# A change to a kernel

A Trainium2 kernel in raw Bass. Each change is traced through the code before it is run; then its result is given, and at the end why.

## The inputs

The reference program's inputs, by name, type and shape:

~~~text
L0_attn_x: float32 [8, 256, 128]
L0_attn_norm_w: float32 [128]
L0_attn_in_proj_w: float32 [772, 128]
L0_attn_conv_w: float32 [256, 4]
L0_attn_conv_b: float32 [256]
L0_attn_A_log: float32 [4]
L0_attn_D: float32 [4]
L0_attn_dt_bias: float32 [4]
L0_attn_out_proj_w: float32 [128, 256]
L0_ffn_norm_gamma: float32 [128]
L0_ffn_slot_norm_gamma: float32 [128]
L0_ffn_slot_embeds: float32 [8, 64, 128]
L0_ffn_w1: float32 [8, 128, 512]
L0_ffn_b1: float32 [8, 512]
L0_ffn_w2: float32 [8, 512, 128]
L0_ffn_b2: float32 [8, 128]
L0_c: float32 [8, 128]
L0_wmod: float32 [128, 768]
~~~

## The kernel

This version passes the check below. Parts that the changes do not touch are left out, as marked.

~~~python
import concourse.bass as bass
from concourse import mybir
from contextlib import ExitStack
def kernel_body(
    nc: bass.Bass,
    x: bass.AP,
    norm_w: bass.AP,
    in_proj_w: bass.AP,
    conv_w: bass.AP,
    conv_b: bass.AP,
    A_log: bass.AP,
    D: bass.AP,
# ... lines 13 to 24 left out
):
# ... lines 26 to 29 left out
    B, L, DM = x.shape
    H = A_log.shape[0]
    DI = out_proj_w.shape[1]
    HD = DI // H
    TAPS = conv_w.shape[1]
    E, S, _ = slot_embeds.shape
    HID = w1.shape[2]
    P = 128
    CT = DI // P
    NT = L // P
    SL = E * S
    MT = SL // P
    HC = HID // P
    BP = 2
    TP = BP * NT
    W = BP * L
# ... lines 46 to 53 stand in the diff
    ctx = ExitStack()
    with ctx:
        def sb(name, shape, dt=fp32):
            return ctx.enter_context(nc.sbuf_tensor(name, shape, dt))
        per_pass = {}
        def sem(name, count=1):
            per_pass[name] = count
            return name, [ctx.enter_context(nc.semaphore(f"{name}_{j}")) for j in range(2)]
        def wait(eng, s, j, it, k=None):
            name, sems = s
            n = per_pass[name]
            eng.wait_ge(sems[j], it * n + (n if k is None else k))
        def wait_before(eng, s, j, it):
            name, sems = s
            if it:
                eng.wait_ge(sems[j], it * per_pass[name])
        ident = sb("ident", [P, P])
        ident_b = sb("ident_b", [P, P], bf16)
        neg_ident = sb("neg_ident", [P, P], bf16)
# ... lines 73 to 79 stand in the diff
        wmod_sb = as_loaded[:, ROW_BLOCKS * P:(ROW_BLOCKS + 6) * P]
        se_nat = as_loaded[:, (ROW_BLOCKS + 6) * P:(ROW_BLOCKS + 6 + MT) * P].rearrange("p (n d) -> p n d", n=MT)
        wo_nat = as_loaded[:, (ROW_BLOCKS + 6 + MT) * P:(ROW_BLOCKS + 6 + MT + CT) * P]
        se_sq = as_loaded[:, (ROW_BLOCKS + 6 + MT + CT) * P:(ROW_BLOCKS + 7 + MT + CT) * P]
        spare = as_loaded[:, (ROW_BLOCKS + 7 + MT + CT) * P:(ROW_BLOCKS + 7 + MT + 2 * CT + 2 * BP * CT) * P]
        spare = spare.rearrange("p (n k d) -> p n k d", k=CT, d=P)
# ... lines 86 to 92 stand in the diff
        snT = sb("snT", [P, SL])
        convw = sb("convw", [P, CT, TAPS])
        d_col = sb("d_col", [P, CT])
        blk = sb("blk", [P, 2, H])
        dtb_row = sb("dtb_row", [P, H])
# ... lines 98 to 100 left out
        RCB = RB2 + E
        RNW = RCB + CT
        RG, RSG = RNW + 1, RNW + 2
        VR = RSG + 1
        vec_nat = sb("vec_nat", [VR, P])
        vecT = sb("vecT", [P, VR])
        c_nat = sb("c_nat", [B, P])
        cT = sb("cT", [P, B])
# ... lines 109 to 119 stand in the diff
        bst = two("bst", [P, TP, 6])
        mv = two("mv", [P, TP, 2])
# ... lines 122 to 126 left out
        xntok = two("xntok", [P, TP, P])
        xnT = two("xnT", [P, W])
# ... lines 129 to 141 stand in the diff
        rshift = two("rshift", [P, NT], bf16)
        cshift = two("cshift", [P, MT], bf16)
        rcs = two("rcs", [P, MT])
# ... lines 145 to 152 stand in the diff
            for n in ("s_c", "s_vec", "s_wmod", "s_wmod_b", "s_w", "s_dt", "s_wo", "s_se", "s_small")]
        s_pool = ctx.enter_context(nc.semaphore("s_pool"))
# ... lines 155 to 161 stand in the diff
        mods_in = sem("mods_in", 16 * BP)
        var_done = sem("var_done")
        root_done = sem("root_done", 2)
        h_done = sem("h_done", TP)
        ms_done = sem("ms_done")
        basis_done = sem("basis_done", 2)
        xn_done = sem("xn_done")
# ... lines 169 to 180 stand in the diff
        cum_ps = sem("cum_ps")
        parts_done = sem("parts_done")
        parts_ps = sem("parts_ps")
        ksm_done = sem("ksm_done")
# ... lines 185 to 190 stand in the diff
        seg_done = sem("seg_done", 6)
        m_done = sem("m_done", 6)
# ... lines 193 to 197 left out
        h2_done = sem("h2_done", TP)
# ... lines 199 to 214 left out
        slotsT_done = sem("slotsT_done", 2)
# ... lines 216 to 227 left out
        s_rows_bc = ctx.enter_context(nc.semaphore("s_rows_bc"))
        eo_sum = ctx.enter_context(nc.semaphore("eo_sum"))
        eo_ps = ctx.enter_context(nc.semaphore("eo_ps"))
        eo_done = ctx.enter_context(nc.semaphore("eo_done"))
# ... lines 232 to 234 left out
        rden_done = ctx.enter_context(nc.semaphore("rden_done"))
# ... lines 236 to 238 left out
        EARLY = B - BP
        VV, NABS, EDT, U, U2, PP, DTH, WD = range(8)
# ... lines 241 to 247 stand in the diff
        ACT_TANH = 1
        ACT_WIN = ACT_TANH + 2
# ... lines 250 to 255 left out
        def pipeline(eng, visits, once=()):
            todo = sorted([(turns[j + 2 * it], n, j, it) for n, (turns, _) in enumerate(visits)
                           for it in range(PASSES) for j in range(2)]
                          + [(turn, n, None, None) for n, (turn, _) in enumerate(once)])
            for _, n, j, it in todo:
                if j is None:
                    once[n][1]()
                    continue
                visits[n][1](j, it)
        def of_batch(bi):
            return slice(bi * NT, (bi + 1) * NT)
        def tile_cols(t, n=P):
            return slice(t * n, t * n + n)
        block = ctx.enter_context(nc.Block())
        @block.sync
        def _(sp):
# ... lines 272 to 351 left out
            for j in range(2):
                wait(sp, y_sent, j, B // 2 - 1)
        @block.gpsimd
        def _(pool):
            nc.gpsimd.memset(ones_sq[:, :], 1.0).then_inc(s_pool, 1)
            pool.wait_ge(s_pool, 1)
            nc.gpsimd.affine_select(out=ident[:, :], in_=ones_sq[:, :], compare_op=ALU.is_equal, fill=0.0, base=0,
                                    pattern=[[1, P]], channel_multiplier=-1).then_inc(s_pool, 1)
# ... lines 360 to 378 stand in the diff
                pool.wait_ge(s_act0, ACT_SE)
# ... lines 380 to 385 stand in the diff
                    nc.gpsimd.tensor_scalar(root[j][:, tiles], src(j)[:, tiles],
                                            (LN_EPS, RMS_EPS, NORM_FLOOR ** 2 / DM)[kind], None,
                                            ALU.max if kind == 2 else ALU.add).then_inc(pool_own[1][j], 1)
                    wait(pool, pool_own, j, it, at)
                    nc.gpsimd.tensor_tensor(root[j][:, tiles], root[j][:, tiles], neg_half[:, tiles], ALU.pow
                                            ).then_inc(ready[1][j], 1)
                return visit
            def var_root(bi):
                return inverse_root(0, var2_done, POOL_VAR + bi, var_root_done, variances, bi + 1, of_batch(bi))
            def ms_root(bi):
                return inverse_root(2, ms2_done, POOL_MS + bi, ms_root_done, mean_squares, bi + 1, of_batch(bi))
            def add_basis(j, it):
# ... lines 398 to 409 left out
            def gate_weights(j, it):
# ... lines 411 to 417 left out
            def softplus(j, it):
# ... lines 419 to 436 left out
                nc.gpsimd.tensor_tensor(d[:, PP, :], d[:, PP, :], d[:, U4, :], ALU.mult).then_inc(pool_own[1][j], 1)
                wait(pool, pool_own, j, it, POOL_DT + 7)
                nc.gpsimd.tensor_tensor(d[:, PP, :], d[:, PP, :], d[:, DTH, :], ALU.add).then_inc(pool_own[1][j], 1)
                wait(pool, pool_own, j, it, POOL_DT + 8)
                nc.gpsimd.tensor_tensor(d[:, PP, :], d[:, PP, :], d[:, U, :], ALU.mult).then_inc(pool_own[1][j], 1)
                wait(pool, pool_own, j, it, POOL_DT + 9)
                nc.gpsimd.tensor_tensor(d[:, DTH, :], d[:, PP, :], d[:, VV, :], ALU.add).then_inc(pool_own[1][j], 1)
                if it == 0:
                    pool.wait_ge(s_act0, ACT_SMALL)
                wait(pool, pool_own, j, it, POOL_DT + 10)
                nc.gpsimd.tensor_tensor(d[:, WD, :].rearrange("p (t h) -> p t h", h=H),
                                        d[:, DTH, :].rearrange("p (t h) -> p t h", h=H),
                                        expA_t[:, :].unsqueeze(1).broadcast_to((P, TP, H)), ALU.mult
                                        ).then_inc(w_done[1][j], 1)
# ... lines 451 to 459 stand in the diff
        @block.tensor
        def _(pe):
            def mm(o, lhsT, rhs, start=True, stop=True):
                return nc.tensor.matmul(o, lhsT, rhs, start=start, stop=stop)
            pe.wait_ge(s_pool, POOL_IDENT)
            pe.wait_ge(s_c, 16)
            nc.tensor.transpose(bank[0][:, P:P + B], c_nat[:, :], ident[0:B, 0:B]).then_inc(s_pe0, 1)
            pe.wait_ge(s_wmod, 16)
            pe.wait_ge(s_dve0, DVE_CS)
            pe.wait_ge(s_pool, POOL_IDENT_B)
            one = ident_b[:, 0:1]
            def first_mods(j):
# ... lines 472 to 476 left out
                nc.tensor.matmul(o[:, :, 1, :], one.broadcast_to((P, P)), one.unsqueeze(1).broadcast_to((P, BP, P)),
# ... lines 478 to 487 stand in the diff
                pe.wait_ge(s_wmod_b, 16)
                mm(bank[7][0:B, 0:3 * P], cs[:, :], wmod_sb[:, 0:3 * P], stop=False)
                mm(bank[7][0:B, P:2 * P], one.broadcast_to((P, B)), one.broadcast_to((P, P)), start=False)
                mm(bank[4][0:B, 0:3 * P], cs[:, :], wmod_sb[:, 3 * P:6 * P], stop=False)
                mm(bank[4][0:B, P:2 * P], one.broadcast_to((P, B)), one.broadcast_to((P, P)), start=False
                   ).then_inc(s_pe0, 1)
            def t_wo():
# ... lines 495 to 498 left out
                q.then_inc(s_pe0, 1)
            def t_slot_embeds():
                pe.wait_ge(s_act0, ACT_SE_UNIT)
# ... lines 502 to 505 left out
            def t_xn(j, it):
                wait(pe, xn_done, j, it)
                wait_before(pe, comb_done, j, it)
                if j == 1 and it == 0:
                    pe.wait_ge(s_act0, ACT_WO)
# ... lines 511 to 514 left out
                def visit(j, it):
                    wait(pe, xn2_done, j, it, bi + 1)
                    for n in range(NT):
                        q = nc.tensor.transpose(bank[4 * j + bi][:, L + n * P:L + (n + 1) * P],
                                                xn2tok[j][:, bi * NT + n, 0:P], ident[:, :])
                    q.then_inc(xn2T_ps[1][j], 1)
                return visit
            def project1(j, it):
                b0, b1, b2, b3 = bank[4 * j:4 * j + 4]
# ... lines 524 to 556 stand in the diff
                o4 = o[:, 0:TP * H].rearrange("p (b n h) -> p b n h", b=BP, n=NT)
                mm(o4[:, :, 1, :], ones_sq[:, :], w4[:, :, 0, :], start=False).then_inc(cum_ps[1][j], 1)
            def part_rows(j, it):
                wait(pe, parts_done, j, it)
                o = bank[4 * j + 2][:, :].bitcast(bf16)
                for t in range(TP):
                    q = nc.tensor.transpose(o[:, tile_cols(t)], Q[j][:, t, :], ident_b[:, :])
# ... lines 564 to 570 stand in the diff
                            t = bi * NT + n
                            q = nc.tensor.transpose(bank[4 * j + bi][:, tile_cols(n * CT + k)],
                                                    xhT[j][:, k, tile_cols(t)], ident[:, :])
                    q.then_inc(xht_ps[1][j], 1)
            def segment(f):
                def visit(j, it):
                    bi, g = divmod(f, 3)
                    o = bank[4 * j + 2 + f % 2]
                    if f == 0:
# ... lines 580 to 598 stand in the diff
                    wait(pe, dtx_done, j, it, bi + 1)
                    if it == 0:
                        pe.wait_ge(s_act0, ACT_SMALL)
# ... lines 602 to 605 left out
                    wait(pe, m_done, j, it, 3 * bi + 3)
# ... lines 607 to 689 left out
            def t_slots(bi):
                def visit(j, it):
                    wait(pe, slots_done, j, it, bi + 1)
                    wait(pe, comb_done, j, it, 2 * bi + 2)
                    for m in range(MT):
# ... lines 695 to 702 stand in the diff
                      ((30, 36, 90, 96), project_out(0)), ((35, 38, 95, 98), y_of(1)),
# ... lines 704 to 710 left out
            def early_hidden():
                wait(pe, slotsT_done, 0, PASSES - 1)
                wait(pe, slotsT_done, 1, 0)
# ... lines 714 to 769 left out
        def _(act):
            A = nc.scalar.activation
# ... lines 772 to 786 left out
            def rsm_rows(j):
                act.wait_ge(s_pool, POOL_ALL)
                return A(rsm[j][:, :, :], blk[:, 1, :].unsqueeze(2).broadcast_to((P, H, W)), ACT.Copy)
            rsm_rows(0)
            def slot_squares():
                act.wait_ge(s_se, 16)
                for m in range(MT):
                    A(se_sq[:, :], se_nat[:, m, :], ACT.Square, scale=float(DM) ** -0.5,
                      accum_out=se_ss[:, m:m + 1]).then_inc(s_act0, 1)
                    act.wait_ge(s_act0, ACT_SE - MT + m + 1)
            def scale_win():
                act.wait_ge(s_dve0, DVE_VEC)
# ... lines 799 to 805 stand in the diff
                    q = A(se_nat[:, m, :], se_nat[:, m, :], ACT.Identity, scale=se_r[:, m:m + 1])
                q.then_inc(s_act0, 1)
            def copy_wo():
                act.wait_ge(s_pe0, PE_WO)
                A(woT[:, :, :], bank[7][:, 0:CT * P].rearrange("p (k d) -> p k d", k=CT), ACT.Copy).then_inc(s_act0, 1)
            def copy_sn():
                act.wait_ge(s_dve0, DVE_G)
                act.wait_ge(s_pe0, PE_SE)
                A(snT[:, :], bank[4][:, :], ACT.Identity, scale=g_all[:, :]).then_inc(s_act0, 1)
            def small_rows():
                act.wait_ge(s_small, N_SMALL)
# ... lines 817 to 828 left out
            def mean_squares1(j, it):
                squares(j, it, xntok[j], range(TP), h_done).then_inc(ms_done[1][j], 1)
            def mean_squares2(bi):
                def visit(j, it):
                    squares(j, it, xn2tok[j], range(bi * NT, (bi + 1) * NT), h2_done).then_inc(ms2_done[1][j], 1)
                return visit
            def copy_xnT(j, it):
                wait(act, xnT_ps, j, it)
                A(xnT[j][:, :], bank[4 * j + 3][:, :], ACT.Copy).then_inc(xnT_done[1][j], 1)
            def copy_xn2T(bi):
                def visit(j, it):
                    wait(act, xn2T_ps, j, it, bi + 1)
                    A(xn2T[j][:, bi * L:(bi + 1) * L], bank[4 * j + bi][:, L:2 * L], ACT.Copy
                      ).then_inc(xn2T_done[1][j], 1)
                return visit
            def first_tap(j, it):
# ... lines 845 to 863 stand in the diff
                    wait(act, conv_done, j, it, k + 1)
                    A(xhT[j][:, k, :], xcT[j][:, k, :], ACT.Silu).then_inc(silu_done[1][j], 1)
                return visit
# ... lines 867 to 874 stand in the diff
            def decay(f):
                def visit(j, it):
                    wait(act, seg_ps, j, it, f + 1)
                    if f >= 3:
                        wait(act, m_done, j, it, f - 2)
                    A(seg_e[j][:, f % 3, :], bank[4 * j + 2 + f % 2][:, :], ACT.Exp).then_inc(seg_done[1][j], 1)
                return visit
            def copy_logits(bi):
                def visit(j, it):
                    for n in range(NT):
                        wait(act, lt_ps, j, it, 2 * bi + n + 1)
                        A(lt_sb[j][:, n, :], bank[4 * j + (2, 0)[bi] + n][:, :], ACT.Copy).then_inc(lt_done[1][j], 1)
                return visit
            def exps(bi):
                def visit(j, it):
                    for n in range(NT):
                        wait(act, shift_ps, j, it, 4 * bi + n + 1)
                        A(e_disp[j][:, n, :], bank[4 * j + (2, 0)[bi] + n][:, :], ACT.Exp).then_inc(disp_done[1][j], 1)
                    for m2 in range(2):
                        wait(act, shift_ps, j, it, 4 * bi + NT + m2 + 1)
                        A(combT[:, mods(j, it, bi), 2 * m2:2 * m2 + 2, :].rearrange("p b m t -> p (b m t)"),
                          bank[4 * j + (0, 2)[bi] + m2][:, :], ACT.Exp).then_inc(comb_done[1][j], 1)
                return visit
            def copy_slotsT(bi):
                def visit(j, it):
                    wait(act, slotsT_ps, j, it, bi + 1)
                    A(slotsT[:, :, mods(j, it, bi), :].rearrange("p e b s -> p e (b s)"),
# ... lines 902 to 911 stand in the diff
                      ((44, 48, 97, 102), copy_xn2T(0)), ((45, 49, 99, 103), copy_logits(0)),
# ... lines 913 to 915 left out
            pipeline(act, visits, once=[(1, scale_win), (2, slot_squares), (4, unit_slots), (5, small_rows),
                                        (10, copy_wo), (11, copy_sn), (13, lambda: rsm_rows(1).then_inc(s_act0, 1))])
# ... lines 918 to 928 left out
        def _(dve):
            V = nc.vector
# ... lines 931 to 943 left out
            def step(j, it, q, own=own_rest):
                name, sems = own
                done[j][name] = done[j][name] % per_pass[name] + 1
                q.then_inc(sems[j], 1)
                wait(dve, own, j, it, done[j][name])
# ... lines 949 to 965 left out
                def visit(j, it):
                    statistics_of(j, it, 1, range(bi * NT, (bi + 1) * NT), own_rest, var2_done)
                    wait(dve, var2_done, j, it, bi + 1)
                    wait(dve, mods_in, j, it)
                    centre(j, it, 1, [bi], own_rest)
                return visit
            def vectors():
# ... lines 973 to 983 left out
            def rows_of_mods():
                dve.wait_ge(s_pe0, PE_ROWS)
                for g, o in ((0, bank[7]), (1, bank[4])):
                    q = V.tensor_copy(mod_rows[:, 3 * g:3 * g + 3, :], o[0:B, 0:3 * P].rearrange("b (m d) -> b m d", m=3))
                step0(q)
# ... lines 989 to 997 stand in the diff
                return mods_bc[j][:, bi, m, :]
# ... lines 999 to 1021 left out
                def visit(j, it):
                    wait(dve, var_root_done, j, it, bi + 1)
                    modulation(j, it, 1, [bi], h2_done)
                return visit
            def unit1(j, it):
                wait(dve, root_done, j, it, 2)
                V.tensor_tensor(xntok[j][:, :, :], hh[j][:, :, :], root[j][:, :].unsqueeze(2).broadcast_to((P, TP, P)),
                                ALU.mult).then_inc(xn_done[1][j], 1)
            def unit2(bi):
                def visit(j, it):
                    wait(dve, ms_root_done, j, it, bi + 1)
                    V.tensor_tensor(xn2tok[j][:, of_batch(bi), 0:P], hh[j][:, of_batch(bi), :],
                                    root[j][:, of_batch(bi)].unsqueeze(2).broadcast_to((P, NT, P)), ALU.mult
# ... lines 1035 to 1045 stand in the diff
                wait(dve, edt_done, j, it)
                d = dv[j]
                yield V.tensor_scalar(d[:, U, :], d[:, EDT, :], 2.0, None, ALU.add)
# ... lines 1049 to 1055 stand in the diff
                        q = V.scalar_tensor_tensor(acc[:, :, back:L], src[:, :, 0:L - back],
                                                   convw[:, k, TAPS - 1 - back:TAPS - back],
# ... lines 1058 to 1060 left out
                    q.then_inc(conv_done[1][j], 1)
                    yield None
            def conv_and_softplus(j, it):
                name, sems = own_rest
                chains, last = [conv_steps(j, it), softplus_steps(j, it)], [0, 0]
                while any(chains):
                    for n in range(2):
# ... lines 1068 to 1077 left out
                        if q is not None:
                            done[j][name] = done[j][name] % per_pass[name] + 1
# ... lines 1080 to 1085 stand in the diff
                def part(i):
                    return Q[j][:, :, PART_ROW + i * H:PART_ROW + (i + 1) * H]
# ... lines 1088 to 1091 left out
                V.tensor_copy(part(2), r).then_inc(parts_done[1][j], 1)
            def dt_times_x(j, it):
                for bi in range(BP):
                    wait(dve, xht_ps, j, it, bi + 1)
                    V.tensor_tensor(
                        dtx[j][:, bi * NT:(bi + 1) * NT, :].rearrange("p t (h d) -> p (t h) d", h=H),
                        bank[4 * j + bi][:, :].rearrange("p (g d) -> p g d", d=HD),
                        dv[j][:, DTH, bi * NT * H:(bi + 1) * NT * H].unsqueeze(2).broadcast_to((P, NT * H, HD)),
                        ALU.mult).then_inc(dtx_done[1][j], 1)
# ... lines 1101 to 1117 stand in the diff
                    wait(dve, y_ps, j, it, bi + 1)
                    v = (slice(None), slice(None), slice(bi * L, (bi + 1) * L))
                    V.tensor_tensor(xhT[j][v], bank[4 * j + bi][:, :].rearrange("p (k t) -> p k t", k=CT), zsT[j][v],
                                    ALU.mult).then_inc(yg_done[1][j], 1)
                return visit
            def x1(bi):
                def visit(j, it):
                    wait(dve, basis_done, j, it, 1)
                    wait(dve, o_ps, j, it, bi + 1)
                    step(j, it, V.tensor_tensor(x1_tile(j, it, bi * NT, NT),
                                                bank[4 * j + bi][:, 0:L].rearrange("p (t d) -> p t d", t=NT),
                                                basis[j][:, of_batch(bi), :], ALU.add))
                return visit
            def token_max(bi):
                def visit(j, it):
                    for n in range(NT):
                        wait(dve, lt_done, j, it, 2 * bi + n + 1)
                        with nc.allow_low_precision("the shift of a softmax"):
                            q = V.reduce_max(rshift[j][:, n:n + 1], lt_sb[j][:, n, :], AX.X)
                    q.then_inc(rshift_done[1][j], 1)
                return visit
            def slot_max(bi):
                def visit(j, it):
                    for m2 in range(2):
                        wait(dve, ls_ps, j, it, 2 * bi + m2 + 1)
                        with nc.allow_low_precision("the shift of a softmax"):
                            q = V.reduce_max(cshift[j][:, 2 * m2:2 * m2 + 2],
                                             bank[4 * j + (0, 2)[bi] + m2][:, :].rearrange("p (m t) -> p m t", m=2), AX.X)
                    q.then_inc(cshift_done[1][j], 1)
# ... lines 1147 to 1159 left out
            visits = [((0, 4, 52, 57), statistics1), ((1, 6.5, 54, 59), centre1), ((2, 8, 58, 61), modulate1),
# ... lines 1161 to 1166 left out
                      ((40, 46, 100, 106), statistics2(1)), ((43, 48, 103, 108), modulate2(1)),
                      ((44, 50, 104, 109), unit2(0)), ((47, 53, 107, 111), unit2(1)),
# ... lines 1169 to 1175 stand in the diff
                    dve.wait_ge(eo_ps, 2 * it + g + 1)
                    o = eo[:, 4 * g:4 * g + 4, it, 0:P]
                    V.tensor_tensor(o, bank[4 + 2 * (it % 2) + g][:, :].rearrange("p (b d) -> p b d", d=P),
                                    b2_bc[:, it, :].unsqueeze(1).broadcast_to((P, 4, P)), ALU.add).then_inc(eo_sum, 1)
                    dve.wait_ge(eo_sum, 2 * it + g + 1)
                    V.tensor_tensor(o, o, gate_bc[:, 4 * g:4 * g + 4, :], ALU.mult).then_inc(eo_done, 1)
            for it in range(B // 2):
                for j in range(2):
                    for n in range(NT):
# ... lines 1185 to 1187 left out
                        V.reciprocal(rden[j][:, n:n + 1], ps[:, P:P + 1]).then_inc(rden_done, 1)
# ... lines 1189 to 1210 left out
~~~

## The check

Each version is built for the chip and then run in the instruction-level simulator with its race detector on. The run must end, and the outputs must be finite and agree with the reference within bounds. A version can fail by a data race, a semaphore race, a deadlock, NaN or inf, wrong values, a read of memory that it has not written, or a refusal by the build. The simulator fills memory that was never written with NaN and refuses most reads of bytes that still belong to an earlier tile. The race detector takes semaphore waits and drains, with what follows from them, as order. Queue order serves between TensorE's matmuls and transposes, except in the row-tile case below; on another engine it does not order a compute instruction's write after an earlier compute instruction's read, whatever the distance. It also counts as data races, when nothing orders them, two engines on one PSUM bank and 32-partition quadrant, reads included; two matmuls from different row tiles of one tiling mode into one bank and quadrant; and two Pool instructions in which different Q7 cores both read or both write the same 16 partitions, the cores being counted from each operand's start partition. A wait on an engine's compute instruction covers its earlier compute instructions. Most reads of SBUF or PSUM bytes last written under another tensor's name are refused, padding included.

## Change 1, to the kernel above

~~~diff
--- before.py
+++ after.py
@@ -46,8 +46,11 @@
     LN_EPS, RMS_EPS, NORM_FLOOR = 1e-5, 1e-6, 1e-12
     ROWS = in_proj_w.shape[0]
     ROW_BLOCKS = ROWS // P
-    Z0, X0, B0, C0 = 0, DI, 2 * DI, 2 * DI + P
+    B_BLOCK, C_BLOCK = 2 * DI // P, 2 * DI // P + 1
     DT0 = 2 * DI + 2 * P
+    Z0, X0, U0 = 0, DI, 2 * DI
+    GB = P + H
+    GW = L + H + GB
     ATANH = [1.0, 0.3333333366026371, 0.19999853165964765, 0.14296178997154504, 0.10853287900394966,
              0.1161216461223146]
     PART_ROW = 32
@@ -73,7 +76,6 @@
         ones_sq = sb("ones_sq", [P, P])
         neg_half = sb("neg_half", [P, TP])
         causal = sb("causal", [P, P])
-        future = sb("future", [P, P], bf16)
         eo = sb("eo", [P, B, MT, P + 1])
         as_loaded = eo[:, :, :, :].rearrange("p b m d -> p (b m d)")
         w_nat = as_loaded[:, 0:ROW_BLOCKS * P].rearrange("p (n d) -> p n d", n=ROW_BLOCKS)
@@ -86,7 +88,7 @@
         diag_d = spare[:, 0, :, :]
         wo_gated = [spare[:, 1 + BP * j:1 + BP * (j + 1), :, :] for j in range(2)]
         dt_nat = sb("dt_nat", [H, P])
-        winT = sb("winT", [P, ROWS])
+        winT = sb("winT", [P, 2 * DI + GB])
         woT = sb("woT", [P, CT, P])
         se_ss = sb("se_ss", [P, MT])
         se_r = sb("se_r", [P, MT])
@@ -109,11 +111,11 @@
         cs = sb("cs", [P, B])
         cs_t = sb("cs_t", [P, B])
         g_all = sb("g_all", [P, 1])
-        mod_rows = sb("mod_rows", [B, 6, P])
-        sgn_r = sb("sgn_r", [B, 2, P])
         slotsT = sb("slotsT", [P, E, B, S])
         x1tok = sb("x1tok", [P, B * NT, P])
         combT = sb("combT", [P, B, MT, L])
+        mod_rows = combT[0:B, 0, 1:MT, :].rearrange("b m (n d) -> b (m n) d", d=P)
+        sgn_r = combT[0:B, 0, 0, :].rearrange("b (m d) -> b m d", m=2)
         def two(name, shape, dt=fp32):
             return [sb(f"{name}{j}", shape, dt) for j in range(2)]
         xin = two("xin", [P, TP, P])
@@ -129,13 +131,14 @@
         zsT = two("zsT", [P, CT, W])
         xcT = two("xcT", [P, CT, W])
         xhT = two("xhT", [P, CT, W])
-        BT = two("BT", [P, W])
-        CTr = two("CTr", [P, W])
+        ut = two("ut", [P, BP, L + H])
+        slots_tok = two("slots_tok", [P, W])
+        xn2T = two("xn2T", [P, W])
         dv = two("dv", [P, 8, TP * H])
         Q = two("Q", [P, TP, P], bf16)
         ksm = two("ksm", [P, W], bf16)
         rsm = two("rsm", [P, H, W], bf16)
-        gm = two("gm", [P, BP, 3, P])
+        gm = two("gm", [P, BP * GW + P])
         seg_e = two("seg_e", [P, 3, 512])
         seg_m = two("seg_m", [P, 3, 512])
         xn2tok = two("xn2tok", [P, TP, P + 1])
@@ -145,8 +148,7 @@
         lt_sb = [t[:, 0:NT, :] for t in seg_e]
         e_disp = [t[:, 0:NT, :] for t in seg_m]
         dtx = [t[:, :, :].rearrange("p k t -> p (k t)").rearrange("p (t c) -> p t c", t=TP) for t in xcT]
-        xn2T = CTr
-        slots = [t[:, :].rearrange("p (m d) -> p m d", m=MT) for t in BT]
+        slots = [t[:, :].rearrange("p (m d) -> p m d", m=MT) for t in slots_tok]
         bank = [ctx.enter_context(nc.psum_tensor(f"bank{i}", [P, 512], fp32)) for i in range(8)]
         s_c, s_vec, s_wmod, s_wmod_b, s_w, s_dt, s_wo, s_se, s_small = [
             ctx.enter_context(nc.semaphore(n))
@@ -155,7 +157,7 @@
         s_pe0 = ctx.enter_context(nc.semaphore("s_pe0"))
         s_dve0 = ctx.enter_context(nc.semaphore("s_dve0"))
         s_act0 = ctx.enter_context(nc.semaphore("s_act0"))
-        s_ready = ctx.enter_context(nc.semaphore("s_ready"))
+        s_ut = ctx.enter_context(nc.semaphore("s_ut"))
         s_mod = ctx.enter_context(nc.semaphore("s_mod"))
         s_eo_ones = ctx.enter_context(nc.semaphore("s_eo_ones"))
         x_in = sem("x_in", 16)
@@ -169,12 +171,13 @@
         xnT_ps = sem("xnT_ps")
         xnT_done = sem("xnT_done")
         pool_own = sem("pool_own", 17)
-        proj_ps = sem("proj_ps", 5)
+        proj_ps = sem("proj_ps", 3)
+        ut_done = sem("ut_done")
         z_ps = sem("z_ps", 2)
         nabs_done = sem("nabs_done")
         edt_done = sem("edt_done")
         rec_done = sem("rec_done")
-        xbc_done = sem("xbc_done", 4)
+        tap_done = sem("tap_done", 2)
         conv_done = sem("conv_done", 2)
         silu_done = sem("silu_done", 4)
         w_done = sem("w_done")
@@ -185,6 +188,7 @@
         rsm_in = sem("rsm_in", 16)
         g_ps = sem("g_ps", 2)
         g_done = sem("g_done", 2)
+        g_causal = sem("g_causal", 2)
         xht_ps = sem("xht_ps", 2)
         dtx_done = sem("dtx_done", 2)
         seg_ps = sem("seg_ps", 6)
@@ -241,7 +245,7 @@
         U4 = NABS
         POOL_VAR1, POOL_MS1, POOL_DT, POOL_BASIS, POOL_VAR, POOL_MS = 1, 2, 2, 13, 14, 16
         N_VEC, N_SMALL = 16 * 6, 16 * (3 + H)
-        POOL_IDENT, POOL_IDENT_B, POOL_ALL = 2, 12, 16
+        POOL_IDENT, POOL_IDENT_B, POOL_ALL = 2, 11, 14
         POOL_SE = POOL_ALL + 2
         PE_C, PE_MOD, PE_W, PE_VEC, PE_ROWS, PE_WO, PE_SE = 1, (2, 5), 3, 4, 6, 7, 8
         DVE_C, DVE_CS, DVE_VEC, DVE_G, DVE_ROWS, DVE_GATED = 1, 3, 4, 5, 6, 10
@@ -360,19 +364,16 @@
             nc.gpsimd.affine_select(out=causal[:, :], in_=ones_sq[:, :], compare_op=ALU.is_ge, fill=0.0, base=0,
                                     pattern=[[1, P]], channel_multiplier=-1).then_inc(s_pool, 1)
             nc.gpsimd.memset(neg_half[:, :], -0.5).then_inc(s_pool, 1)
-            nc.gpsimd.memset(future[:, :], 0.0).then_inc(s_pool, 1)
             for j in range(2):
                 nc.gpsimd.memset(Q[j][:, :, 0:3], -1.0).then_inc(s_pool, 1)
                 nc.gpsimd.memset(Q[j][:, :, 3:P], 0.0).then_inc(s_pool, 1)
                 nc.gpsimd.memset(xn2tok[j][:, :, P:P + 1], 1.0).then_inc(s_pool, 1)
-            pool.wait_ge(s_pool, 11)
+            pool.wait_ge(s_pool, 10)
             nc.gpsimd.tensor_copy(ident_b[:, :], ident[:, :]).then_inc(s_pool, 1)
             nc.gpsimd.tensor_single_scalar(neg_ident[:, :], ident[:, :], -1.0, ALU.mult).then_inc(s_pool, 1)
-            nc.gpsimd.affine_select(out=future[:, :], in_=future[:, :], compare_op=ALU.is_ge, fill=-1e30, base=0,
-                                    pattern=[[1, P]], channel_multiplier=-1).then_inc(s_pool, 1)
             nc.gpsimd.tensor_tensor(blk[:, 0, :], ident[:, PART_ROW:PART_ROW + H],
                                     ident[:, PART_ROW + H:PART_ROW + 2 * H], ALU.add).then_inc(s_pool, 1)
-            pool.wait_ge(s_pool, 15)
+            pool.wait_ge(s_pool, 13)
             nc.gpsimd.tensor_tensor(blk[:, 1, :], blk[:, 0, :],
                                     ident[:, PART_ROW + 2 * H:PART_ROW + 3 * H], ALU.add).then_inc(s_pool, 1)
             def slot_roots():
@@ -380,6 +381,18 @@
                 nc.gpsimd.tensor_scalar(se_r[:, :], se_ss[:, :], NORM_FLOOR ** 2 / DM, None, ALU.max).then_inc(s_pool, 1)
                 pool.wait_ge(s_pool, POOL_ALL + 1)
                 nc.gpsimd.tensor_tensor(se_r[:, :], se_r[:, :], neg_half[:, 0:MT], ALU.pow).then_inc(s_pool, 1)
+            def dt_columns():
+                pool.wait_ge(s_act0, ACT_WIN)
+                for j in range(2):
+                    nc.gpsimd.tensor_copy(ut[j][:, :, L:L + H], winT[:, U0 + P:U0 + GB].unsqueeze(1).broadcast_to((P, BP, H))
+                                          ).then_inc(s_ut, 1)
+            def causal_scores(bi):
+                def visit(j, it):
+                    wait(pool, g_done, j, it, bi + 1)
+                    g = gm[j][:, bi * GW:bi * GW + 2 * (L + H)].rearrange("p (n c) -> p n c", n=2)[:, :, 0:P]
+                    nc.gpsimd.affine_select(out=g, in_=g, compare_op=ALU.is_ge, fill=0.0, base=0,
+                                            pattern=[[0, 2], [1, P]], channel_multiplier=-1).then_inc(g_causal[1][j], 1)
+                return visit
             def inverse_root(kind, done, at, ready, src, k, tiles):
                 def visit(j, it):
                     wait(pool, done, j, it, k)
@@ -451,9 +464,9 @@
             var_root1 = inverse_root(0, var_done, POOL_VAR1, root_done, variances, 1, slice(0, TP))
             ms_root1 = inverse_root(1, ms_done, POOL_MS1, root_done, mean_squares, 1, slice(0, TP))
             visits = [((0, 2, 19, 20), var_root1), ((1, 4, 21, 22), ms_root1), ((5, 7, 23, 26), softplus),
-                      ((6, 8, 24, 27), add_basis), ((10, 9, 25, 28), gate_weights), ((11, 12, 29, 30), var_root(0)),
+                      ((6, 8, 24, 27), add_basis), ((10, 9, 25, 28), gate_weights), ((10.2, 9.2, 25.2, 28.2), causal_scores(0)), ((10.4, 9.4, 25.4, 28.4), causal_scores(1)), ((11, 12, 29, 30), var_root(0)),
                       ((13, 16, 31, 34), var_root(1)), ((14, 17, 32, 35), ms_root(0)), ((15, 18, 33, 36), ms_root(1))]
-            pipeline(pool, visits, once=[(3, slot_roots)])
+            pipeline(pool, visits, once=[(0.5, dt_columns), (3, slot_roots)])
             for j in range(2):
                 wait(pool, slotsT_done, j, PASSES - 1)
             nc.gpsimd.memset(eo[:, :, :, P:P + 1], 1.0).then_inc(s_eo_ones, 1)
@@ -478,10 +491,11 @@
                                  start=False, stop=True, skip_group_check=True).then_inc(s_pe0, 1)
             first_mods(0)
             pe.wait_ge(s_w, 16)
-            for n in range(ROW_BLOCKS):
-                q = nc.tensor.transpose(bank[1 + n // 4][:, tile_cols(n % 4)], w_nat[:, n, :], ident[:, :])
+            for n in range(2 * CT):
+                nc.tensor.transpose(bank[1][:, tile_cols(n)], w_nat[:, n, :], ident[:, :])
+            mm(bank[2][:, 0:P], w_nat[:, C_BLOCK, :], w_nat[:, B_BLOCK, :])
             pe.wait_ge(s_dt, 16)
-            nc.tensor.transpose(bank[2][:, 2 * P:2 * P + H], dt_nat[:, :], ident[0:H, 0:H]).then_inc(s_pe0, 1)
+            nc.tensor.transpose(bank[2][:, P:GB], dt_nat[:, :], ident[0:H, 0:H]).then_inc(s_pe0, 1)
             pe.wait_ge(s_vec, N_VEC)
             nc.tensor.transpose(bank[0][:, 0:VR], vec_nat[:, :], ident[0:VR, 0:VR]).then_inc(s_pe0, 1)
             def mod_products():
@@ -524,33 +538,28 @@
                 wait(pe, xnT_done, j, it)
                 if it == 0:
                     pe.wait_ge(s_act0, (ACT_WIN, ACT_SN)[j])
-                for t in range(TP):
-                    q = mm(b3[:, t * H:(t + 1) * H], xnT[j][:, tile_cols(t)], winT[:, DT0:ROWS])
-                q.then_inc(proj_ps[1][j], 1)
+                wait_before(pe, slotsT_done, j, it)
+                mm(b2[:, :], winT[:, U0:U0 + P], xnT[j][:, :]).then_inc(proj_ps[1][j], 1)
                 wait_before(pe, slots_done, j, it)
                 mm(b0[:, :], winT[:, X0:X0 + P], xnT[j][:, :]).then_inc(proj_ps[1][j], 1)
                 mm(b1[:, :], winT[:, X0 + P:X0 + 2 * P], xnT[j][:, :]).then_inc(proj_ps[1][j], 1)
-                wait_before(pe, slotsT_done, j, it)
-                mm(b2[:, :], winT[:, B0:B0 + P], xnT[j][:, :]).then_inc(proj_ps[1][j], 1)
+            def scores(j, it):
+                wait(pe, ut_done, j, it)
+                if it == 0:
+                    pe.wait_ge(s_ut, j + 1)
+                for bi in range(BP):
+                    o = bank[4 * j + 3 - bi]
+                    mm(o[:, 0:L + H], xnT[j][:, tile_cols(bi * NT)], ut[j][:, bi, :])
+                    mm(o[:, L + H:GW], xnT[j][:, tile_cols(bi * NT + 1)], ut[j][:, bi, P:L + H]).then_inc(g_ps[1][j], 1)
             def project2(j, it):
-                wait(pe, nabs_done, j, it)
-                mm(bank[4 * j + 3][:, :], winT[:, C0:C0 + P], xnT[j][:, :]).then_inc(proj_ps[1][j], 1)
-                wait(pe, xbc_done, j, it, 3)
-                mm(bank[4 * j + 2][:, :], winT[:, Z0:Z0 + P], xnT[j][:, :]).then_inc(z_ps[1][j], 1)
+                wait(pe, g_done, j, it, 1)
+                mm(bank[4 * j + 3][:, :], winT[:, Z0:Z0 + P], xnT[j][:, :]).then_inc(z_ps[1][j], 1)
             def project3(j, it):
-                wait(pe, xbc_done, j, it, 4)
-                mm(bank[4 * j + 3][:, :], winT[:, Z0 + P:Z0 + 2 * P], xnT[j][:, :]).then_inc(z_ps[1][j], 1)
-            def scores(j, it):
-                wait(pe, xbc_done, j, it)
-                for bi in range(BP):
-                    wait(pe, conv_done, j, it, bi + 1)
-                    o = bank[4 * j + bi]
-                    t0 = bi * L
-                    mm(o[:, 0:L], BT[j][:, t0:t0 + P], CTr[j][:, t0:t0 + L])
-                    mm(o[:, L:L + P], BT[j][:, t0 + P:t0 + L], CTr[j][:, t0 + P:t0 + L]).then_inc(g_ps[1][j], 1)
+                wait(pe, g_done, j, it, 2)
+                mm(bank[4 * j + 2][:, :], winT[:, Z0 + P:Z0 + 2 * P], xnT[j][:, :]).then_inc(z_ps[1][j], 1)
             def running_sums(j, it):
                 wait(pe, w_done, j, it)
-                wait(pe, silu_done, j, it, 1)
+                wait(pe, silu_done, j, it, 2)
                 o = bank[4 * j + 2]
                 mm(o[:, 0:TP * H], causal[:, :], dv[j][:, WD, :], stop=False)
                 w4 = dv[j][:, WD, :].rearrange("p (b n h) -> p b n h", b=BP, n=NT)
@@ -564,7 +573,7 @@
                 q.then_inc(parts_ps[1][j], 1)
             def t_xh(j, it):
                 for bi in range(BP):
-                    wait(pe, g_done, j, it, bi + 1)
+                    wait(pe, conv_done, j, it, bi + 1)
                     wait(pe, silu_done, j, it, 4)
                     for n in range(NT):
                         for k in range(CT):
@@ -580,19 +589,15 @@
                         wait(pe, ksm_done, j, it)
                         wait(pe, rsm_in, j, it)
                     if f == 1:
-                        wait(pe, silu_done, j, it, 2)
+                        wait(pe, silu_done, j, it, 1)
                     if f >= 2:
                         wait(pe, seg_done, j, it, f - 1)
                     if g < 2:
                         mm(o[:, :], ksm[j][:, bi * L:bi * L + P],
-                           rsm[j][:, 2 * g:2 * g + 2, bi * L:(bi + 1) * L], stop=False)
-                        mm(o[:, :].rearrange("p (h t) -> p h t", h=2)[:, :, 0:P], ident_b[:, :],
-                           future[:, :].unsqueeze(1).broadcast_to((P, 2, P)), start=False).then_inc(seg_ps[1][j], 1)
+                           rsm[j][:, 2 * g:2 * g + 2, bi * L:(bi + 1) * L]).then_inc(seg_ps[1][j], 1)
                     else:
                         mm(o[:, :], ksm[j][:, bi * L + P:bi * L + L],
-                           rsm[j][:, :, bi * L + P:(bi + 1) * L], stop=False)
-                        mm(o[:, :].rearrange("p (h t) -> p h t", h=H), ident_b[:, :],
-                           future[:, :].unsqueeze(1).broadcast_to((P, H, P)), start=False).then_inc(seg_ps[1][j], 1)
+                           rsm[j][:, :, bi * L + P:(bi + 1) * L]).then_inc(seg_ps[1][j], 1)
                 return visit
             def y_of(bi):
                 def visit(j, it):
@@ -695,8 +700,8 @@
                         q = nc.tensor.transpose(bank[4 * j + 2][:, tile_cols(m)], slots[j][:, m, :], ident[:, :])
                     q.then_inc(slotsT_ps[1][j], 1)
                 return visit
-            visits = [((2, 7, 61, 64), t_xn), ((4, 9, 65, 68), project1), ((6, 11, 66, 70), project2),
-                      ((8, 13, 69, 73), project3), ((10, 14, 71, 76), scores), ((12, 16, 72, 77), running_sums),
+            visits = [((2, 7, 61, 64), t_xn), ((4, 9, 65, 68), project1), ((8, 13, 69, 73), project2),
+                      ((10, 14, 71, 76), project3), ((6, 11, 66, 70), scores), ((12, 16, 72, 77), running_sums),
                       ((15, 20, 74, 82), part_rows), ((17, 23, 75, 83), t_xh), ((18, 25, 78, 85), segment(0)),
                       ((19, 26, 79, 86), segment(1)), ((21, 28, 80, 89), segment(2)), ((22, 31, 81, 91), segment(3)),
                       ((24, 32, 84, 92), y_of(0)), ((27, 33, 87, 93), segment(4)), ((29, 34, 88, 94), segment(5)),
@@ -799,7 +804,7 @@
                 act.wait_ge(s_pe0, PE_W)
                 w = vecT[:, RNW:RNW + 1]
                 A(winT[:, 0:512], bank[1][:, :], ACT.Identity, scale=w).then_inc(s_act0, 1)
-                A(winT[:, 512:ROWS], bank[2][:, 0:ROWS - 512], ACT.Identity, scale=w).then_inc(s_act0, 1)
+                A(winT[:, U0:U0 + GB], bank[2][:, 0:GB], ACT.Identity, scale=w).then_inc(s_act0, 1)
             def unit_slots():
                 act.wait_ge(s_pool, POOL_SE)
                 for m in range(MT):
@@ -845,19 +850,18 @@
                 for k in range(CT):
                     wait(act, proj_ps, j, it, k + 2)
                     A(xcT[j][:, k, :], bank[4 * j + k][:, :], ACT.Identity, bias=vecT[:, RCB + k:RCB + k + 1],
-                      scale=convw[:, k, TAPS - 1:TAPS]).then_inc(xbc_done[1][j], 1)
-                wait(act, proj_ps, j, it, 4)
-                A(BT[j][:, :], bank[4 * j + 2][:, :], ACT.Copy).then_inc(xbc_done[1][j], 1)
+                      scale=convw[:, k, TAPS - 1:TAPS]).then_inc(tap_done[1][j], 1)
+            def copy_u(j, it):
+                wait(act, proj_ps, j, it, 1)
+                A(ut[j][:, :, 0:L], bank[4 * j + 2][:, :].rearrange("p (b t) -> p b t", b=BP), ACT.Identity,
+                  scale=vecT[:, RNW:RNW + 1]).then_inc(ut_done[1][j], 1)
             def exp_dt(j, it):
                 wait(act, nabs_done, j, it)
                 A(dv[j][:, EDT, :], dv[j][:, NABS, :], ACT.Exp).then_inc(edt_done[1][j], 1)
-            def copy_c(j, it):
-                wait(act, proj_ps, j, it, 5)
-                A(CTr[j][:, :], bank[4 * j + 3][:, :], ACT.Copy).then_inc(xbc_done[1][j], 1)
             def silu_z(k):
                 def visit(j, it):
                     wait(act, z_ps, j, it, k + 1)
-                    A(zsT[j][:, k, :], bank[4 * j + 2 + k][:, :], ACT.Silu).then_inc(silu_done[1][j], 1)
+                    A(zsT[j][:, k, :], bank[4 * j + 3 - k][:, :], ACT.Silu).then_inc(silu_done[1][j], 1)
                 return visit
             def silu_x(k):
                 def visit(j, it):
@@ -867,8 +871,7 @@
             def copy_scores(j, it):
                 for bi in range(BP):
                     wait(act, g_ps, j, it, bi + 1)
-                    A(gm[j][:, bi, :, :].rearrange("p n t -> p (n t)"), bank[4 * j + bi][:, 0:3 * P], ACT.Copy
-                      ).then_inc(g_done[1][j], 1)
+                    A(gm[j][:, bi * GW:(bi + 1) * GW], bank[4 * j + 3 - bi][:, 0:GW], ACT.Copy).then_inc(g_done[1][j], 1)
             def copy_parts(j, it):
                 wait(act, parts_ps, j, it)
                 A(ksm[j][:, :], bank[4 * j + 2][:, :].bitcast(bf16)[:, 0:W], ACT.Copy).then_inc(ksm_done[1][j], 1)
@@ -902,10 +905,10 @@
                       bank[4 * j + 2][:, :].rearrange("p (e s) -> p e s", e=E),
                       ACT.Identity, scale=vecT[:, RG:RG + 1]).then_inc(slotsT_done[1][j], 1)
                 return visit
-            visits = [((0, 6, 53, 56), mean_squares1), ((3, 12, 61, 65), copy_xnT), ((7, 14, 63, 68), exp_dt),
-                      ((8, 15, 64, 69), first_tap), ((9, 17, 66, 73), copy_c), ((16, 22, 70, 76), silu_z(0)),
+            visits = [((0, 6, 53, 56), mean_squares1), ((3, 12, 61, 65), copy_xnT), ((7.8, 14.8, 63.8, 68.8), exp_dt),
+                      ((7.6, 14.6, 63.6, 68.6), first_tap), ((7, 14, 63, 68), copy_u), ((16, 22, 70, 76), silu_z(0)),
                       ((18, 24, 71, 78), silu_z(1)), ((19, 25, 72, 79), silu_x(0)), ((20, 26, 74, 80), silu_x(1)),
-                      ((21, 29, 75, 83), copy_scores), ((23, 31, 77, 85), copy_parts), ((27, 33, 81, 87), decay(0)),
+                      ((7.7, 14.7, 63.7, 68.7), copy_scores), ((23, 31, 77, 85), copy_parts), ((27, 33, 81, 87), decay(0)),
                       ((28, 34, 82, 88), decay(1)), ((30, 35, 84, 89), decay(2)), ((32, 38, 86, 92), decay(3)),
                       ((36, 39, 90, 93), decay(4)), ((37, 40, 91, 94), decay(5)),
                       ((41, 42, 95, 98), mean_squares2(0)), ((43, 47, 96, 101), mean_squares2(1)),
@@ -989,9 +992,6 @@
                 assert n0[0] == DVE_ROWS
                 gate_of(mod_rows[:, 2:6:3, :], sgn_r[:, :, :])
                 assert n0[0] == DVE_GATED
-            def small_vectors():
-                dve.wait_ge(s_small, N_SMALL)
-                dve.wait_ge(s_pool, POOL_ALL)
             def mod_of(j, it, bi, m):
                 if it == 0 and m < 2:
                     return bank[5 + j][:, (2 * bi + m) * P:(2 * bi + m + 1) * P]
@@ -1035,11 +1035,14 @@
                                     ).then_inc(xn2_done[1][j], 1)
                 return visit
             def dt_in(j, it):
-                wait(dve, proj_ps, j, it, 1)
+                if it == 0:
+                    dve.wait_ge(s_small, N_SMALL)
                 d = dv[j]
-                step(j, it, V.tensor_tensor(d[:, VV, :].rearrange("p (t h) -> p t h", h=H),
-                                            bank[4 * j + 3][:, 0:TP * H].rearrange("p (t h) -> p t h", h=H),
-                                            dtb_row[:, :].unsqueeze(1).broadcast_to((P, TP, H)), ALU.add))
+                wait(dve, g_done, j, it)
+                step(j, it, V.tensor_tensor(d[:, VV, :].rearrange("p (b n h) -> p b n h", b=BP, n=NT),
+                                            gm[j][:, 0:BP * GW].rearrange("p (b c) -> p b c", b=BP)[:, :, P:GW]
+                                            .rearrange("p b (n c) -> p b n c", c=GB)[:, :, :, P:GB],
+                                            dtb_row[:, :].unsqueeze(1).unsqueeze(1).broadcast_to((P, BP, NT, H)), ALU.add))
                 V.scalar_tensor_tensor(d[:, NABS, :], d[:, VV, :], -1.0, d[:, VV, :], ALU.mult, ALU.min
                                        ).then_inc(nabs_done[1][j], 1)
             def softplus_steps(j, it):
@@ -1049,7 +1052,7 @@
                 V.reciprocal(d[:, U, :], d[:, U, :]).then_inc(rec_done[1][j], 1)
             def conv_steps(j, it):
                 for k in range(CT):
-                    wait(dve, xbc_done, j, it, k + 1)
+                    wait(dve, tap_done, j, it, k + 1)
                     acc = xcT[j][:, k, :].rearrange("p (b t) -> p b t", b=BP)
                     src = bank[4 * j + k][:, :].rearrange("p (b t) -> p b t", b=BP)
                     for back in range(1, TAPS):
@@ -1080,6 +1083,8 @@
                             last[n] = done[j][name]
                             q.then_inc(sems[j], 1)
             def parts(j, it):
+                if it == 0:
+                    dve.wait_ge(s_pool, POOL_ALL)
                 wait(dve, cum_ps, j, it)
                 cum = bank[4 * j + 2][:, 0:TP * H].rearrange("p (t h) -> p t h", h=H)
                 r = dv[j][:, PP, :].rearrange("p (t h) -> p t h", h=H)
@@ -1101,17 +1106,18 @@
             def weigh(f):
                 def visit(j, it):
                     bi, g = divmod(f, 3)
+                    wait(dve, g_causal, j, it, bi + 1)
                     wait(dve, seg_done, j, it, f + 1)
                     if f >= 3:
                         wait(dve, y_ps, j, it, 1)
                     if g < 2:
-                        n, s = 2, gm[j][:, bi, 0:2, :].rearrange("p n t -> p (n t)")
+                        n, s = 2, gm[j][:, bi * GW:bi * GW + L]
                     else:
-                        n, s = H, gm[j][:, bi, 2, :]
-                    w = 512 // n
-                    V.tensor_tensor(seg_m[j][:, g, :].rearrange("p (h t) -> p h t", h=n),
-                                    seg_e[j][:, g, :].rearrange("p (h t) -> p h t", h=n),
-                                    s.unsqueeze(1).broadcast_to((P, n, w)), ALU.mult).then_inc(m_done[1][j], 1)
+                        n, s = H, gm[j][:, bi * GW + L + H:(bi + 1) * GW - H]
+                    V.scalar_tensor_tensor(seg_m[j][:, g, :].rearrange("p (h t) -> p h t", h=n),
+                                           seg_e[j][:, g, :].rearrange("p (h t) -> p h t", h=n), 1.0,
+                                           s.unsqueeze(1).broadcast_to((P, n, 512 // n)), ALU.min, ALU.mult
+                                           ).then_inc(m_done[1][j], 1)
                 return visit
             def gate(bi):
                 def visit(j, it):
@@ -1169,7 +1175,7 @@
                       ((49, 55, 110, 113), token_max(0)), ((51, 56, 112, 114), slot_max(0)),
                       ((60, 62, 115, 117), norm_slots(0)), ((63, 65, 116, 119), token_max(1)),
                       ((64, 67, 118, 120), slot_max(1)), ((69, 70, 121, 122), norm_slots(1))]
-            pipeline(dve, visits, once=[(3, vectors), (7, rows_of_mods), (9, small_vectors)])
+            pipeline(dve, visits, once=[(3, vectors), (7, rows_of_mods)])
             dve.wait_ge(s_rows_bc, 48)
             for it in range(E // 2):
                 for g in range(2):
~~~

### Trace

1. Hunks in order.
   - Constants: U0=2*DI, GB=P+H, GW=L+H+GB, block indices.
   - Buffers: `future` goes, `winT` narrows, `mod_rows` and `sgn_r` become views of `combT`, `BT`/`CTr` become `ut`, `slots_tok`, `xn2T`, and `gm` turns flat.
   - Semaphores: `s_ut`, `ut_done`, `tap_done`, `g_causal` added, `proj_ps` 3, `xbc_done` and `s_ready` gone, POOL constants lowered.
   - Pool: `future` code removed, `dt_columns` and `causal_scores` added.
   - PE: setup banks 1 and 2, project1/2/3, scores, running sums, t_xh, segment, order.
   - ACT: winT copy, copy_u, silu banks, copy_scores, turns.
   - DVE: small_vectors removed, dt_in reads `gm`, `parts` waits, weigh uses min.

2. Shapes. The bank use implies P=128, DI=256, CT=2, L=256, NT=2, H=4, W=512, MT=4. So GB=132, GW=392, `winT` is 644 wide and `gm` 912. A 392-column score output fits a 512-word bank.

3. Algebra of the folded weights. `mm(bank[2][:, 0:P], w_nat[:, C_BLOCK, :], w_nat[:, B_BLOCK, :])` gives M[d,m]=sum C[n,d]B[n,m]. The winT copy scales d by the norm weight; project1's b2 contracts d; `copy_u` scales m by the same weight. Then xnT against `ut` gives B_s·C_t. Columns 256:260 of `ut` are the dt weights, already scaled. Blocks 4 and 5 are B and C. Values agree.

4. Setup PSUM. Four transposes fill bank 1 exactly; bank 2 takes columns 0:128, then dt at 128:132. The later start flag clears bits, not data, as the Trainium skill's PSUM page states, and nothing accumulates there. `s_pe0` still gains one for PE_W; `s_act0` still gains two in `scale_win`.

5. Pool counts: 4 setup instructions plus 6 memsets make 10; ident_b 11, neg_ident 12, blk0 13, blk1 14. The waits at 10 and 13, and POOL_IDENT_B=11, POOL_ALL=14, agree. `dt_columns` counts on `s_ut`, leaving POOL_SE undisturbed.

6. Layout of `gm`. The first matmul fills 0:260, the second 260:392. `dt_in` takes 128:392 in two groups of 132, then 128:132, so 256:260 and 388:392: the dt values. Three free dimensions match the three-dimensional pattern of tensor_tensor. `causal_scores` takes two groups at step 260, 0:128 and 260:388; for bi=1 the parent slice ends at 392+520=912, in bounds. Its predicate is t-s>=0, correct for scores laid out [s,t]. Its bytes are disjoint from those `dt_in` reads, so an overlap in time would be harmless.

7. Does `weigh` see unmasked scores? `wait(dve, g_causal, j, it, bi + 1)` closes it. Could the next pass's copy overwrite `gm` early? Project1 first waits for slotsT_done of the former pass, which lies behind m_done, y and slots, so those reads have ended.

8. Banks through a pass.
   - b2: project1, read by copy_u; scores bi=1 writes it after ut_done; project3 after g_done 2; running_sums after silu_done 2, which is silu_z(1) on bank 2.
   - Bank 3: copy_xnT, then scores bi=0 after ut_done (a later ACT instruction); project2 after g_done 1; segment(1) after silu_done 1, which is silu_z(0) on bank 3.
   - Banks 0 and 1: t_xh waits conv_done bi+1, covering the DVE reads and the ACT taps before them.

9. Removed waits. Small inputs: `dt_in` now waits N_SMALL; convolution shares a visit with softplus, which needs nabs from dt_in. POOL_ALL: `parts` waits before Q writes. First write of bank 2 in a later pass: `wait_before(pe, slotsT_done, j, it)` moved in front of it.

10. Deadlock, first pass. ACT copy_u j=0 at 7 lies behind mean_squares1 j=1 at 6, which needs DVE modulate1 j=1 at 8. Is dt_in j=0 earlier than 8 on DVE? Its turn is left out, but the old dt_in read `dtb_row` behind small_vectors at 9, which puts it later. PE scores at 6 needs dt_columns, Pool turn 0.5, needing only scale_win. exp_dt at 7.8 comes after copy_scores at 7.7, which dt_in needs, so the order is right. running_sums j=0 (PE 12) needs ACT 18; ACT 14.7 for j=1 needs PE 11, which comes first. running_sums j=1 (16) needs ACT 24, behind copy_parts j=0 at 23, fed by PE 15.

11. Pool serves j=1 causal at 9.2 before j=0 at 10.2, after softplus j=1 at 7. Could j=0 weigh be needed by that softplus? PE running_sums j=1 at 16 already precedes segment(0) j=0 at 18, so softplus j=1 must finish before weigh j=0 has data.

12. Second pass. dt_in now hangs on slotsT_done, hence on norm_slots(1) at DVE 69. If dt_in j=0 stood at 66 or 68 the queue would lock. Counting the unprinted whole-number turns: 71–99 with 101, 102, 105 make 32, which equals 16 unprinted visit kinds per j; 66 and 68 then fall to unit1. That supports dt_in after 70, though the list is left out. ACT copy_u at 63 takes the old exp_dt turn, and the old first_tap at 64 already needed slotsT_done, so copy_slotsT stands earlier.

13. `mod_rows` in `combT`: batch 0, partitions 0:B, written by DVE early and overwritten by exps of batch 0. Are the DMA reads over by then? The `statistics2` visit waits `mods_in`, well before that exp. Whether later mods_in loads or the gate rows come from these SBUF rows lies in left-out sync lines; the verdict cannot rest on it.

14. Without the -1e30 mask, exp for t<s may be large, even infinite if the decay sums exceed about 88. `ALU.min` with 1.0 makes it 1, and the score there is exactly 0, so products stay finite. Causal entries have exp at most about 1, so min keeps them. Only a check on intermediates would object, and input magnitudes are not printed.

15. Space changes by +13504 (ut 4160, two buffers 8192, gm 1152) and -13056, so +448 bytes per partition; the total cannot be formed. The new Pool operands are SBUF only.

16. Weighing: no printed line shows a fault. The likely outcome is a pass. The riskiest access is `weigh` reading `gm` after Pool's in-place mask, closed by the g_causal wait. Remaining risks are an infinite exponential and the unseen readers of `mod_rows`.

Verdict before the run: it passes the check (chance of passing: 72 in 100).

### Result

The version produced NaN or inf.

~~~text
NonfiniteError: dt.float32@bank2_set:[[512, 128], [1, 512]]_acted has 1146 nonfinite elements, 1.7486572265625%
~~~

## Trying a fix

Step 14 found the infinite exponential but excused it. The message counts 1146 nonfinite values of 65,536 in the activation over `bank2`, likely `decay` with `ACT.Exp`; `ALU.min` comes too late. Arguments need masking before `Exp` in every segment bank. Unused `gm[0]` padding can hold `future`.

~~~diff
--- before.py
+++ after.py
@@ -140,4 +140,5 @@
         rsm = two("rsm", [P, H, W], bf16)
         gm = two("gm", [P, BP * GW + P])
+        future = gm[0][:, :].bitcast(bf16)[:, 2 * BP * GW:2 * BP * GW + P]
         seg_e = two("seg_e", [P, 3, 512])
         seg_m = two("seg_m", [P, 3, 512])
@@ -246,5 +247,5 @@
         POOL_VAR1, POOL_MS1, POOL_DT, POOL_BASIS, POOL_VAR, POOL_MS = 1, 2, 2, 13, 14, 16
         N_VEC, N_SMALL = 16 * 6, 16 * (3 + H)
-        POOL_IDENT, POOL_IDENT_B, POOL_ALL = 2, 11, 14
+        POOL_IDENT, POOL_IDENT_B, POOL_ALL = 2, 12, 16
         POOL_SE = POOL_ALL + 2
         PE_C, PE_MOD, PE_W, PE_VEC, PE_ROWS, PE_WO, PE_SE = 1, (2, 5), 3, 4, 6, 7, 8
@@ -365,14 +366,17 @@
                                     pattern=[[1, P]], channel_multiplier=-1).then_inc(s_pool, 1)
             nc.gpsimd.memset(neg_half[:, :], -0.5).then_inc(s_pool, 1)
+            nc.gpsimd.memset(future[:, :], 0.0).then_inc(s_pool, 1)
             for j in range(2):
                 nc.gpsimd.memset(Q[j][:, :, 0:3], -1.0).then_inc(s_pool, 1)
                 nc.gpsimd.memset(Q[j][:, :, 3:P], 0.0).then_inc(s_pool, 1)
                 nc.gpsimd.memset(xn2tok[j][:, :, P:P + 1], 1.0).then_inc(s_pool, 1)
-            pool.wait_ge(s_pool, 10)
+            pool.wait_ge(s_pool, 11)
             nc.gpsimd.tensor_copy(ident_b[:, :], ident[:, :]).then_inc(s_pool, 1)
             nc.gpsimd.tensor_single_scalar(neg_ident[:, :], ident[:, :], -1.0, ALU.mult).then_inc(s_pool, 1)
+            nc.gpsimd.affine_select(out=future[:, :], in_=future[:, :], compare_op=ALU.is_ge, fill=-1e30, base=0,
+                                    pattern=[[1, P]], channel_multiplier=-1).then_inc(s_pool, 1)
             nc.gpsimd.tensor_tensor(blk[:, 0, :], ident[:, PART_ROW:PART_ROW + H],
                                     ident[:, PART_ROW + H:PART_ROW + 2 * H], ALU.add).then_inc(s_pool, 1)
-            pool.wait_ge(s_pool, 13)
+            pool.wait_ge(s_pool, 15)
             nc.gpsimd.tensor_tensor(blk[:, 1, :], blk[:, 0, :],
                                     ident[:, PART_ROW + 2 * H:PART_ROW + 3 * H], ALU.add).then_inc(s_pool, 1)
@@ -595,8 +599,12 @@
                     if g < 2:
                         mm(o[:, :], ksm[j][:, bi * L:bi * L + P],
-                           rsm[j][:, 2 * g:2 * g + 2, bi * L:(bi + 1) * L]).then_inc(seg_ps[1][j], 1)
+                           rsm[j][:, 2 * g:2 * g + 2, bi * L:(bi + 1) * L], stop=False)
+                        mm(o[:, :].rearrange("p (h t) -> p h t", h=2)[:, :, 0:P], ident_b[:, :],
+                           future[:, :].unsqueeze(1).broadcast_to((P, 2, P)), start=False).then_inc(seg_ps[1][j], 1)
                     else:
                         mm(o[:, :], ksm[j][:, bi * L + P:bi * L + L],
-                           rsm[j][:, :, bi * L + P:(bi + 1) * L]).then_inc(seg_ps[1][j], 1)
+                           rsm[j][:, :, bi * L + P:(bi + 1) * L], stop=False)
+                        mm(o[:, :].rearrange("p (h t) -> p h t", h=H), ident_b[:, :],
+                           future[:, :].unsqueeze(1).broadcast_to((P, H, P)), start=False).then_inc(seg_ps[1][j], 1)
                 return visit
             def y_of(bi):
~~~

The mask puts future arguments near -1e30 before `Exp`, so all six segments stay finite. Pool again reaches 12 for `ident_b` and 16 in all; `parts` orders setup before the segment matmuls. The mask lies in columns 784:848 of `gm[0]`, which no score copy touches, so space is unchanged. The bitcast view and a fault hidden in later phases are the remaining risks, both modest. Chance of passing: 85 in 100.

The patched version passed the check.

The pass confirms that the arguments needed masking ahead of `ACT.Exp`; the patched version was not run on a chip. The patch cures the overflow. It gives up dropping `future` and the second matmul of each segment, but not the buffer's space. `causal_scores` and `ALU.min` stay, now redundant up to rounding. That the padding of `gm[0]` is unused rests partly on left-out lines. No run tested a hunk alone.

## Why change 1 failed

The check lists "NaN or inf" as a failure of its own, and the message is about an activation's result on the way, not an output. Before the change `future` put about -1e30 on each entry with t < s, so exp gave 0. On a chip, by the code's arithmetic, min(inf, 1.0) is 1 and the score there is zeroed, so outputs would likely survive; that was not run.

The trace in hindsight. Step 14 reached the place and closed it wrongly with "Only a check on intermediates would object". The check names "NaN or inf" beside "wrong values", and the result shows that it covers intermediates. Such a check was treated as hypothetical, and the finite product was taken as enough.

The code gave a sign before the run. The new `ALU.min` with 1.0 has effect only where the exponential exceeds 1, which, rounding aside, only the unmasked entries can do, and nothing in the code bounds how far.

Up to 127 steps of decay separate two entries of a 128-block, so an average above roughly 0.7 per step overflows. Step 16 listed the infinite exponential as a leftover risk and ranked the `gm` ordering as riskiest. It should have ranked the exponential first. Its sentence "no printed line shows a fault" is false: the deleted `future` matmul ahead of the unchanged `ACT.Exp` is printed.

To carry over. When a mask is moved from before an exponential to after it, bound the exponent of the masked entries: a later min may keep the product finite (a zeroed factor alone does not, since inf times 0 is NaN), but the exponential itself can overflow, and a check on intermediates stops there.
